# A change to a kernel

A Trainium2 kernel in raw Bass. Each change is traced through the code before it is run; then its result is given, and at the end why.

## The inputs

From the reference program:

~~~python
kernel_name = 'mk_gps_d1_gnn_r32_6d92fe'
~~~

The reference program's inputs, by name, type and shape:

~~~text
x: float32 [625, 1024]
src: int32 [10000]
dst: int32 [10000]
L0_gnn_W: float32 [4, 1024, 256]
L0_gnn_a_l: float32 [4, 256]
L0_gnn_a_r: float32 [4, 256]
L0_mix_w_qkv: float32 [1024, 3072]
L0_mix_w_o: float32 [1024, 1024]
L0_ffn_weight: float32 [1024, 1024]
L0_ffn_bias: float32 [1024]
~~~

## The kernel

This version passes the check below. Parts that the changes do not touch are left out, as marked.

~~~python
import concourse.bass as bass
from concourse import mybir
from contextlib import ExitStack
def gps_layer(nc, x, edges, a_lr, weights, ffn_weights, bias, out):
    f32, f32r, bf16 = mybir.dt.float32, mybir.dt.float32r, mybir.dt.bfloat16
    f16, i16, i32, fp8 = mybir.dt.float16, mybir.dt.int16, mybir.dt.int32, mybir.dt.float8e4
    ALU, ACT = mybir.AluOpType, mybir.ActivationFunctionType
    AX = mybir.AxisListType
    ds = bass.ds
    N, D = x.shape
    P = 125
    NT = N // P
    KT = D // 128
    HEADS, F = 4, 256
    CH = 512
    DK, PAIR = 64, 128
# ... lines 17 to 21 left out
    assert NT * P == N and ET * P == E
    SPART = (N + 2) // 3
# ... lines 24 to 27 left out
    TILES = UNITS * UT
    ULOAD = 4
    UPAD = (UNITS + ULOAD - 1) // ULOAD * ULOAD
    BATCH, TWO = 8, 2
    BG = BATCH // TWO
    NROUTE = ET // BATCH
    NOH = (TILES + BATCH - 1) // BATCH
    RSLOTS = 4
    OHSLOTS = 10
    CODE0 = 1024
    assert CODE0 + P * SPART < 0x7C00 and 2 * SPART <= 512 and NT == 5 and ET % BATCH == 0
    MAGIC = 12582912.0
    NEG = -1.0e38
    NEG_FLOOR = -4.0e37
    SLOPE, LN_EPS, DEN_EPS = 0.2, 1e-5, 1e-6
    Z_CH, KV_CH = 2, 4
    N1 = N // 2 // 2 * 2
    HALVES = [(slice(0, N1), slice(0, N1)), (slice(N1 - N % 2, N), slice(N1, N))]
    ELS = 4
    RQ = (Z_CH + KV_CH) * KT
    ZU = Z_CH * KT
    UPS = 2 * NT
# ... lines 50 to 55 stand in the diff
        AREA = 60480
        RAW, WHI, WLO = 126016, 134208, 142400
        KVO, CNT, MSK, ELB, GAT = 150592, 154752, 161024, 167296, 172320
        PHI, TERN, TMP, FRAW, IOTA, END = 174752, 184992, 193184, 203424, 207520, 209472
        ctx.enter_context(nc.sbuf_tensor("arena", [128, END], mybir.dt.uint8))
        def at(name, shape, dtype, offset):
            return nc.alloc_sbuf_tensor_at(name, shape, dtype, offset=base + offset)
        def sb(name, shape, dtype=f32):
            return ctx.enter_context(nc.sbuf_tensor(name, shape, dtype))
        x_sb = at("x_sb", [P, NT, D], f32, 0)
        act_hi = at("act_hi", [128, KT, N], f32r, 20480)
        act_lo = at("act_lo", [128, KT, N], f32r, 40480)
        z_parts = at("z_parts", [P, 4, NT, CH], f32r, AREA)
        z_hi, z_lo = [z_parts[:, 0], z_parts[:, 3]], [z_parts[:, 1], z_parts[:, 2]]
        k_sb = at("k_sb", [P, NT, CH], f32, AREA + 40960)
        v_sb = at("v_sb", [P, NT, HP, 2, DK + 1], f32, AREA + 51200)
        bucket_iota = at("bucket_iota", [P, NB, ET], f16, AREA)
        member = at("member", [P, NB * ET], f16, AREA + 2400)
        upto = at("upto", [P, 2 + NB * ET], i16, AREA + 4800)[:, 1:]
        place = at("place", [P, NB, ET], i16, AREA + 9632)
# ... lines 76 to 110 left out
        counts = at("counts", [P, NT, N], i16, CNT)
        no_edge = at("no_edge", [P, NT, N], bf16, MSK)
        el_rows = at("el_rows", [P, 2, N], f32, ELB)
        q_t = at("q_t", [128, NPAIR, N], f32, CNT)
        score = at("score", [P, 2, N], f32, GAT)
        exp_a = at("exp_a", [P, N], f32, GAT + 5024)
        exp_b = at("exp_b", [P, N], f32, GAT + 7552)
        prob = at("prob", [P, 2, N], f32, GAT + 10080)
        pt_hi = at("pt_hi", [P, NT, P], f32r, GAT + 15104)
        pt_lo = at("pt_lo", [P, NT, P], f32r, GAT + 17632)
        junk = [at("junk", [P, ELS, F], f32, AREA + 30720 + 5 * 5376), at("junk_late", [P, ELS, F], f32, FRAW)]
        normed = at("normed", [P, NT, D], f32, RAW)
        norm_t = at("norm_t", [128, KT, N], f32, 20480)
# ... lines 124 to 131 left out
        ident = sb("ident", [128, 128])
# ... lines 133 to 138 left out
        elr = sb("elr", [P, NT, 2 + HEADS])
        sm = sb("sm", [P, UPS, 6])
        ssum = sb("ssum", [P, UPS])
        rsum = sb("rsum", [P, UPS])
# ... lines 143 to 147 left out
        ps = ctx.enter_context(nc.psum_tensor("ps", [128, 8, 512], f32))
        pt_ps = ps[:, 5:8, :].rearrange("p b (c q) -> p (b c) q", q=128)
        AGG = 7
        def sem(name):
            return ctx.enter_context(nc.semaphore(name))
# ... lines 153 to 159 left out
        kv_zero = sem("kv_zero")
        edge, masks, totals, ranked = sem("edge"), sem("masks"), sem("totals"), sem("ranked")
        routes, route_used = sem("routes"), sem("route_used")
        slots, count_out = sem("slots"), sem("count_out")
        cols_p, cols_ps, cols_ready = sem("cols_p"), sem("cols_ps"), sem("cols_ready")
        oh_ready, oh_used = sem("oh_ready"), sem("oh_used")
        count_done = sem("count_done")
        bank_free = sem("bank_free")
        ln_s, ln_r, ln_std = sem("ln_s"), sem("ln_r"), sem("ln_std")
        row_mid, row_ready, row_t = sem("row_mid"), sem("row_ready"), sem("row_t")
        act_ready = sem("act_ready")
        up = sem("up")
        w_hi_ready, w_ready = sem("w_hi_ready"), sem("w_ready")
        w_lo_z, w_neg = sem("w_lo_z"), sem("w_neg")
        lo_in = [sem(f"lo_in{s}") for s in range(QUAD)]
        abs_in = [sem(f"abs_in{s}") for s in range(FABS)]
        buckets_in = sem("buckets_in")
        w_used = sem("w_used")
        proj_done = sem("proj_done")
# ... lines 179 to 185 stand in the diff
        pt_done, pt_hi_ready, pt_ready = sem("pt_done"), sem("pt_hi_ready"), sem("pt_ready")
        agg_done, agg_free = sem("agg_done"), sem("agg_free")
        rs = sem("rs")
        k_min, k_exp, k_ready = sem("k_min"), sem("k_exp"), sem("k_ready")
        q_done, q_min, q_exp, q_ready = sem("q_done"), sem("q_min"), sem("q_exp"), sem("q_ready")
        ones_v, kv_done, kv_free = sem("ones_v"), sem("kv_done"), sem("kv_free")
        f_abs, fscale, fs_ps = sem("f_abs"), sem("fscale"), sem("fs_ps")
        f_above, f_tern = sem("f_above"), sem("f_tern")
        num_done, at_den, at_rec, attn_ready = sem("num_done"), sem("at_den"), sem("at_rec"), sem("attn_ready")
        attn_t, attn_hi, attn_lo = sem("attn_t"), sem("attn_hi"), sem("attn_lo")
        wo_done, x1, normed_in = sem("wo_done"), sem("x1"), sem("normed_in")
        ln_b, ln_p = sem("ln_b"), sem("ln_p")
        gm, gm_ps = sem("gm"), sem("gm_ps")
        norm_ps, norm_out = sem("norm_ps"), sem("norm_out")
        held, quant, quant_ready = sem("held"), sem("quant"), sem("quant_ready")
        biased, ffn_done, y_ready, stored = sem("biased"), sem("ffn_done"), sem("y_ready"), sem("stored")
        LNB = 11
        KEPT = 3
        PARTS = [(0, CH), (CH, D)]
        LAST_PARTS = [(0, CH), (CH, CH + CH // 2), (CH + CH // 2, D)]
        NUNIT = HEADS * NT
# ... lines 207 to 212 stand in the diff
            return f_raw[:, u % FABS, :] if u % FABS < 2 else f_more[:, u % FABS - 2, :]
        def lo_count(n):
            return n // QUAD - (0 if n % QUAD >= DLOW % QUAD else 1)
        def row_ps(t, b):
            return ps[:, (5, 3)[t % 2] + b, :].rearrange("p (c q) -> p c q", q=128)[:, :, :P]
        def stream_q(i):
            return RQ + i if i < QUAD else RQ + QUAD + 2 * (i - QUAD) + 1
        def stream_o(i):
            return RQ + QUAD + 2 * i if i < NU - QUAD else RQ + NU + i
        NSTREAM = RQ + 2 * NU
        EARLY = RQ + QUAD
        PB = [3, 3, 2]
        def parts_of(t):
            return LAST_PARTS if t == NT - 1 else PARTS
        def part_bank(t, i):
            return 2 * (t % 2) + i
        def norm_bank(t, b):
            return ps[:, 4 + 2 * (t % 2) + b, :].rearrange("p (c q) -> p c q", q=128)[:, :, :P]
        def norm_part(t, b):
# ... lines 232 to 234 left out
        def _(sp):
            CUTS = [(0, P // 16 * 16), (P // 16 * 16, P)]
            for t in range(NT):
                if t == 1:
                    for lo, hi in CUTS:
                        sp.dma_start(edge_i[lo:hi, :, :], edges.rearrange("a (p t) -> p a t", p=P)[lo:hi, :, :])\
                          .then_inc(edges_in, 16)
                if 2 <= t <= 3:
                    for s in range(2 * t - 4, 2 * t - 2):
                        sp.dma_start(w_raw[:, s, :], weights[s]).then_inc(raw_in[s], 16)
                for lo, hi in CUTS:
                    sp.dma_start(x_sb[lo:hi, t, :], x[t * P + lo:t * P + hi, :]).then_inc(x_in[t], 16)
            def load_quad(q, split=False):
                for s in range(QUAD):
                    if not split:
                        sp.wait_ge(w_ready, q * QUAD + (s + 1 - QUAD))
                    elif isinstance(q, int) and (q - 1) * QUAD + s < DLOW:
                        sp.wait_ge(w_lo_z, s + 1)
                    else:
                        sp.wait_ge(w_neg, q * QUAD + (s + 1 - QUAD - DLOW))
                    sp.dma_start(w_raw[:, s, :], weights[ds(q * QUAD + s, 1)].rearrange("a p n -> p (a n)"))\
                      .then_inc(raw_in[s], 16)
            def load_abs(u):
                sp.dma_start(abs_home(u), ffn_weights[u]).then_inc(abs_in[u % FABS], 16)
            load_quad(1)
            for u in range(FABS):
                load_abs(u)
            for lo, hi in CUTS:
                sp.dma_start(alr_first[lo:hi].rearrange("p s a f -> p s (a f)"),
                             bass.AP(a_lr.tensor, 0, [[0, hi - lo], [D, 2], [1, CH]])).then_inc(alr_in, 16)
                sp.dma_start(alr_last[lo:hi, :], bass.AP(a_lr.tensor, 2 * D - F, [[0, hi - lo], [1, F]])).then_inc(alr_in, 16)
            QA = EARLY // QUAD + 1
            load_quad(2, split=True)
            for u in range(FABS, NU):
                sp.wait_ge(f_abs, u - FABS + 1)
                load_abs(u)
# ... lines 271 to 277 stand in the diff
                for s in range(2):
                    u = q * 2 + (s + 2 - 2 * QA)
                    sp.wait_ge(f_tern, u - 1)
                    sp.dma_start(f_raw[:, s, :], ffn_weights[ds(u, 1)].rearrange("a p n -> p (a n)"))\
                      .then_inc(f_in[s], 16)
            for u in range(2 + 2 * (NSTREAM // QUAD - QA), NU):
                sp.wait_ge(f_tern, u - 1)
                sp.dma_start(f_raw[:, u % 2, :], ffn_weights[u]).then_inc(f_in[u % 2], 16)
            sp.wait_ge(q_done, 1)
            for lo, hi in CUTS:
                sp.dma_start(bias_sb[lo:hi, :], bass.AP(bias.tensor, 0, [[0, hi - lo], [1, D]])).then_inc(bias_in, 16)
            for t in range(NT):
                for i, (lo, hi) in enumerate(parts_of(t)):
                    sp.wait_ge(y_ready, 2 * t + i + 1)
                    for r0, r1 in CUTS:
                        sp.dma_start(out[t * P + r0:t * P + r1, lo:hi], x_sb[r0:r1, t, lo:hi]).then_inc(stored, 16)
            sp.wait_ge(stored, 2 * 16 * (2 * NT + 1))
        @block.gpsimd
        def _(pool):
            pool.memset(zeros[:], 0.0).then_inc(zeros_in, 1)
# ... lines 298 to 301 left out
            pool.memset(ident[:], 0.0).then_inc(consts, 1)
            pool.wait_ge(consts, 4)
            pool.affine_select(out=ident[:], in_=ident[:], compare_op=ALU.not_equal, fill=1.0, base=0,
# ... lines 305 to 343 left out
            for t in range(NT):
# ... lines 345 to 347 left out
                for lo in range(0, D, D // 4):
                    sl = slice(lo, lo + D // 4)
                    pool.tensor_tensor(x_sb[:, t, sl], x_sb[:, t, sl], bias_sb[:, sl], ALU.add).then_inc(biased, 1)
        @block.scalar
        def _(act):
            def hi_unit(slot):
                act.activation(w_hi[:, slot, :], w_raw[:, slot, :], ACT.Copy).then_inc(w_hi_ready, 1)
# ... lines 355 to 363 left out
            def split_rows(t):
                for b in range(2):
                    act.wait_ge(row_t, 2 * t + b + 1)
                    act.activation(act_hi[:, 4 * b:4 * b + 4, t * P:(t + 1) * P], row_ps(t, b),
                                   ACT.Copy).then_inc(act_hi_in, 1)
# ... lines 369 to 395 left out
            def step_split(ci, k, q):
# ... lines 397 to 403 left out
                if not isinstance(ci, int) or ci * KT + k + QUAD >= DLOW:
                    act.activation(w_lo[:, s, :], w_raw[:, s, :], ACT.Copy, scale=-1.0).then_inc(w_neg, 1)
            def split_z(c, sources):
                for nt in range(NT):
                    act.wait_ge(bank_free, c * NT + (nt + 1))
                    act.activation(z_hi[c][:, nt, :], sources[:, nt, :], ACT.Copy).then_inc(z_hi_ready, 1)
                    if c == 0:
                        act.activation(z_lo[c][:, nt, :], sources[:, nt, :], ACT.Copy, scale=-1.0).then_inc(z_neg, 1)
            for k in range(KT - 1):
                step_split(0, k, k // QUAD + 1)
                for u in ((), (), (), (2, 3), (4,), (5, 6), (7,))[k]:
                    abs_of(u)
            for nt in range(NT):
                act.wait_ge(proj_done, nt + 1)
                act.wait_ge(z_used, nt + 1)
                act.activation(tmp[:, nt, :], ps[:P, nt, :], ACT.Copy).then_inc(bank_free, 1)
            step_split(0, KT - 1, 2)
            abs_of(8)
            for k in range(KT - 1):
                if k == QUAD:
                    act.wait_ge(route_used, NROUTE)
                    split_z(0, tmp)
                step_split(1, k, 2 + (k // QUAD + 1))
                for u in ((9, 10), (11, 12), (13, 14), (15,), (), (), ())[k]:
                    abs_of(u)
            z_late = z_lo[1].bitcast(f32)
            for nt in range(NT):
# ... lines 431 to 436 stand in the diff
            for b in range(3):
                n = min(2, NT - 2 * b)
                act.wait_ge(count_done, NT + b + 1)
                act.activation(counts[:, 2 * b:2 * b + n, 2 * SPART:],
                               ps[:P, NT + b, :n * SPART].rearrange("p (n s) -> p n s", s=SPART)[:, :, :N - 2 * SPART],
# ... lines 442 to 447 stand in the diff
                    act.wait_ge(proj_done, (j * 2 + Z_CH) * NT + (nt + 1))
                    act.wait_ge(k_ready, j * NT + (nt + 1))
                    act.wait_ge(z_lo_in, 16 * NT)
                    act.activation(tmp[:, nt, :], ps[:P, nt, :], ACT.Copy).then_inc(bank_free, 1)
            def exp_k(j, nt):
                act.wait_ge(k_min, j * NT + (nt + 1))
                act.activation(k_sb[:, nt, :], k_sb[:, nt, :], ACT.Exp).then_inc(k_exp, 1)
            def exps_of(u, un):
                b = u % 2
                act.wait_ge(st, un * 6 + 6)
                act.wait_ge(pr, un * 2 + 1)
                act.activation(exp_a[:], score[:, b, :], ACT.Exp, bias=sm[:, u, 2:3]).then_inc(exps, 1)
# ... lines 460 to 471 stand in the diff
                        act.wait_ge(agg_done, j * UPS + (u + 1))
                        act.activation(pt_hi[:], pt_ps[:P, 0:NT, :P], ACT.Copy).then_inc(pt_hi_ready, 1)
                        if u + 1 < UPS:
# ... lines 475 to 480 stand in the diff
                        for nt in range(NT):
                            act.wait_ge(proj_done, (j * 2 + (Z_CH + 1)) * NT + (nt + 1))
                            act.wait_ge(ones_v, 1)
                            act.wait_ge(kv_done, j * 2 + 1)
                            act.activation(v_sb[:, nt, :, :, 0:DK],
                                           ps[:P, nt, :].rearrange("p (r h f) -> p r h f", h=2, f=DK),
                                           ACT.Copy).then_inc(bank_free, 1)
                    ci = j * 2 + (Z_CH + g // KT)
                    step_split(ci, g % KT, ci * 2 + (g % KT // QUAD + 1))
            def hi_at(dst, pos):
                act.wait_ge(raw_in[pos % QUAD], 16 * (pos // QUAD + 1))
                act.activation(dst, w_raw[:, pos % QUAD, :], ACT.Copy).then_inc(w_hi_ready, 1)
            def hi_q(i):
                if i + QUAD < NU:
                    if i % 2 == 0:
                        act.wait_ge(w_used, (Z_CH + KV_CH) * (KT - 1) + i // 2 + 1)
                    else:
                        act.wait_ge(q_done, i + 1)
                    hi_at(w_hi[:, i % QUAD, :], stream_q(i + QUAD))
            def exp_q(r):
                for h, (_, kept) in enumerate(HALVES):
                    act.wait_ge(q_min, 2 * r + h + 1)
                    act.activation(q_t[:, r, kept], q_t[:, r, kept], ACT.Exp).then_inc(q_exp, 1)
            def attn_hi_part(t, b):
                act.wait_ge(attn_t, 2 * t + b + 1)
                act.activation(act_hi[:, 4 * b:4 * b + 4, t * P:(t + 1) * P],
                               ps[:, 4 + b, :].rearrange("p (c q) -> p c q", q=128)[:, :, :P],
                               ACT.Copy).then_inc(attn_hi, 1)
# ... lines 509 to 526 left out
            def copy_norm(t, b):
                act.wait_ge(norm_ps, 2 * t + b + 1)
                act.activation(norm_part(t, b), norm_bank(t, b), ACT.Copy).then_inc(norm_out, 1)
# ... lines 530 to 544 left out
            for t in range(NT):
                for b in range(2):
# ... lines 547 to 549 left out
                    act.activation(quant_t[:, t % 2, 4 * b:4 * b + 4, :P], level[:, t % 2, 4 * b:4 * b + 4, :],
                                   ACT.Copy, bias=-MAGIC).then_inc(quant_ready, 1)
        @block.vector
        def _(dve):
# ... lines 554 to 582 left out
            def members():
# ... lines 584 to 591 left out
                dve.tensor_tensor(member.rearrange("p (b e) -> p b e", e=ET), bucket_iota[:],
                                  edge_c.rearrange("p (o e) -> p o e", o=1).broadcast_to([P, NB, ET]),
# ... lines 594 to 609 left out
            def places():
# ... lines 611 to 624 left out
                dve.tensor_tensor(base_t[:], b[5].rearrange("p (b o) -> p b o", o=1).broadcast_to([P, NB, TWO]),
                                  b[3].rearrange("p (b o) -> p b o", o=1).broadcast_to([P, NB, TWO]),
                                  ALU.add).then_inc(ranked, 1)
                dve.wait_ge(ranked, 7)
                dve.tensor_tensor(place.rearrange("p b (e t) -> p b e t", t=TWO),
                                  upto[:, 1:].rearrange("p (b e t) -> p b e t", e=ET // TWO, t=TWO),
                                  base_t.rearrange("p b (o t) -> p b o t", o=1).broadcast_to([P, NB, ET // TWO, TWO]),
# ... lines 632 to 654 left out
            def route_onehots(i):
# ... lines 656 to 658 left out
                def of(t, n):
                    return t[:, BATCH * i:BATCH * (i + 1)].rearrange("p (g o t) -> p g o t", o=1, t=TWO).broadcast_to([P, BG, n, TWO])
                def counted(n):
                    return count_iota[:P, :n, :].rearrange("p (o n) t -> p o n t", o=1).broadcast_to([P, BG, n, TWO])
# ... lines 663 to 678 left out
            def count_onehots(i):
# ... lines 680 to 682 left out
                def of(t, n):
                    return t[:, BATCH * i:BATCH * i + TWO * g].rearrange("p (g o t) -> p g o t", o=1, t=TWO).broadcast_to([128, g, n, TWO])
                def counted(n):
                    return count_iota[:, :n, :].rearrange("p (o n) t -> p o n t", o=1).broadcast_to([128, g, n, TWO])
# ... lines 687 to 731 left out
            split_lo(4)
            codes()
            weight_lo(4)
            places()
            weight_lo(5)
            place_sums()
            unit_columns()
            weight_lo(6)
            dve.wait_ge(row_t, 2 * NT)
            dve.sem_inc(z_used, NT)
            dve.wait_ge(edge, 15)
            dve.wait_ge(ranked, 16)
            dve.wait_ge(consts, 6)
            for i in range(NROUTE):
                route_onehots(i)
                if i == 2:
                    unit_row()
            z_late = z_lo[1].bitcast(f32)
            def z_dots(c, nt, heads=(0, 1)):
# ... lines 751 to 759 stand in the diff
                            in1=alr[c][2 * side + a], op0=ALU.mult, op1=ALU.mult,
                            accum_out=elr[:, nt, col:col + 1]).then_inc(el, 1)
            def z_low(c, nt):
                dve.wait_ge(el, (c * NT + nt) * ELS + (ELS + 1))
                dve.wait_ge(z_hi_ready, c * NT + (nt + 1))
                dve.tensor_tensor(z_lo[c][:, nt, :], (tmp, z_late)[c][:, nt, :], z_hi[c][:, nt, :].bitcast(f32),
                                  ALU.subtract).then_inc(z_used, 1)
            def scale_of():
                dve.wait_ge(fs_ps, 1)
                dve.tensor_scalar(scales[:, 0:1], ps[:, 7, CH - 1:CH], 1.0 / (D * D), None, ALU.mult).then_inc(fscale, 1)
                dve.wait_ge(fscale, 2)
                dve.tensor_scalar(scales[:, 1:2], scales[:, 0:1], 0.5, None, ALU.mult).then_inc(fscale, 1)
                dve.tensor_scalar(scales[:, 2:3], scales[:, 0:1], -0.5, None, ALU.mult).then_inc(fscale, 1)
                dve.wait_ge(fscale, 4)
            dve.wait_ge(alr_in, 2 * 2 * 16)
            dve.sem_inc(el, 1)
            z_dots(0, 0)
            decode()
            for i in range(OHSLOTS):
                if i == FABS:
                    dve.wait_ge(f_abs, NU)
# ... lines 781 to 789 stand in the diff
            dve.sem_inc(k_ready, NT)
            dve.memset(v_sb[:, :, :, :, DK:DK + 1], 1.0).then_inc(ones_v, 1)
            dve.sem_inc(pr, 1)
            def phi_min(j, nt):
                dve.wait_ge(bank_free, (j * 2 + Z_CH) * NT + (nt + 1))
                dve.tensor_scalar(k_sb[:, nt, :], tmp[:, nt, :], 0.0, None, ALU.min).then_inc(k_min, 1)
            def phi_end(j, nt):
                dve.wait_ge(k_exp, j * NT + (nt + 1))
                dve.scalar_tensor_tensor(k_sb[:, nt, :], tmp[:, nt, :], 1.0, k_sb[:, nt, :],
                                         ALU.add, ALU.max).then_inc(k_ready, 1)
            def scores(u, j):
                a, dt = unit(u)
                un = j * UPS + u
                er = sm[:, u, 5:6]
                s0 = un * 6
                dve.tensor_scalar(er, elr[:, dt, ds(j * 2 + (2 + a), 1)], 0.0, None, ALU.add).then_inc(st, 1)
                dve.tensor_tensor_reduce(
                    out=score[:, u % 2, :], in0=no_edge[:, dt, :N],
                    in1=el_rows[:, a, :], scale=1.0, scalar=2 * NEG,
                    op0=ALU.add, op1=ALU.max, accum_out=sm[:, u, 0:1]).then_inc(st, 1)
# ... lines 810 to 818 left out
            def probs(u, j):
                a, dt = unit(u)
                un = j * UPS + u
                dve.wait_ge(exps, un * 2 + 2)
                dve.tensor_tensor(exp_a[:], exp_a[:], exp_b[:], ALU.max).then_inc(pr, 1)
                dve.wait_ge(pr, un * 2 + 2)
                dve.tensor_tensor_reduce(out=prob[:, u % 2, :], in0=exp_a[:], in1=counts[:, dt, :N], scale=1.0,
                                         scalar=0.0, op0=ALU.mult, op1=ALU.add,
                                         accum_out=ssum[:, u:u + 1]).then_inc(pr, 1)
            def take(u, j):
                un = j * UPS + u
                dve.wait_ge(pt_hi_ready, un + 1)
                dve.tensor_tensor(pt_lo[:], pt_ps[:P, 0:NT, :P], pt_hi[:].bitcast(f32),
                                  ALU.subtract).then_inc(pt_ready, 1)
            def add_gat(u, j):
                a, dt = unit(u)
                un = j * UPS + u
                dve.tensor_scalar(rsum[:, u:u + 1], ssum[:, u:u + 1], 1e-30, None, ALU.max).then_inc(rs, 1)
                dve.wait_ge(rs, un * 2 + 1)
                dve.reciprocal(rsum[:, u:u + 1], rsum[:, u:u + 1]).then_inc(rs, 1)
                dve.wait_ge(rs, un * 2 + 2)
                dve.wait_ge(agg_done, un + 2)
                cols = ds(j * 2 * F + a * F, F)
                dve.scalar_tensor_tensor(x_sb[:, dt, cols], ps[:P, AGG, :F], rsum[:, u:u + 1],
# ... lines 843 to 853 stand in the diff
                    for nt in range(NT):
                        z_low(1, nt)
                for u in range(UPS):
# ... lines 857 to 862 stand in the diff
                        probs(u + 1, j)
# ... lines 864 to 871 stand in the diff
                        z_dots(1, nt, [a])
                for b in range(2):
                    dve.wait_ge(kv_done, j * 2 + (b + 2))
                    dve.wait_ge(kv_zero, 1)
                    for h in range(2):
                        rws = slice(h * DK, (h + 1) * DK)
                        src = ps[rws, 5 + b, :2 * (DK + 1)].rearrange("p (r f) -> p r f", f=DK + 1)
                        dst = kv_blocks[rws, ds(j * HP + 2 * b, 2), :]
                        dve.tensor_copy(dst[:, :, h * DK:(h + 1) * DK], src[:, :, :DK]).then_inc(kv_free, 1)
                        dve.tensor_copy(dst[:, :, PAIR + h:PAIR + h + 1], src[:, :, DK:DK + 1]).then_inc(kv_free, 1)
            def ternary(u):
                b, c, k = u % 2, u // KT, u % KT
                dve.wait_ge(f_in[b], 16 * (u // 2 + 1))
                if u >= 2:
                    dve.wait_ge(f_tern, u - 1)
                dve.tensor_scalar(above[:, b, :], f_raw[:, b, :], scales[:, 1:2], None, ALU.is_gt,
                                  saturate=False).then_inc(f_above, 1)
                dve.wait_ge(f_above, u + 1)
                dve.scalar_tensor_tensor(tern[:, k, c * CH:(c + 1) * CH], f_raw[:, b, :], scales[:, 2:3],
                                         above[:, b, :], ALU.is_lt, ALU.subtract,
                                         saturate=False).then_inc(f_tern, 1)
            def attention(t, parts):
# ... lines 894 to 898 left out
                    dve.wait_ge(at_den, 3 * t + b + 1)
                    dve.reciprocal(den_of(t, b), den_of(t, b)).then_inc(at_rec, 1)
                for b in parts:
                    dve.wait_ge(at_rec, 3 * t + b + 1)
                    if t >= 2 and b == 0:
                        dve.wait_ge(attn_t, 2 * (t - 1))
                    src, dv, n = num_of(b), den_of(t, b), PB[b]
                    dst = rows[:, t % 2, 3 * b * PAIR:(3 * b + n) * PAIR].rearrange("p (r f) -> p r f", f=PAIR)
                    for h in range(2):
                        dve.tensor_tensor(dst[:, :, h * DK:(h + 1) * DK], src[:, :, h * DK:(h + 1) * DK],
                                          dv[:, :, h:h + 1].broadcast_to([P, n, DK]), ALU.mult).then_inc(attn_ready, 1)
            def num_of(b):
                return ps[:P, 7 - b, :PB[b] * (PAIR + 2)].rearrange("p (r f) -> p r f", f=PAIR + 2)
            def den_of(t, b):
                return den[:, t % 2, 6 * b:6 * b + 2 * PB[b]].rearrange("p (r h) -> p r h", h=2)
            def attn_split(t, b):
                dve.wait_ge(attn_hi, 2 * t + b + 1)
                sl = (slice(None), slice(4 * b, 4 * b + 4), slice(t * P, (t + 1) * P))
                dve.tensor_tensor(act_lo[sl], ps[:, 4 + b, :].rearrange("p (c q) -> p c q", q=128)[:, :, :P],
                                  act_hi[sl].bitcast(f32), ALU.subtract).then_inc(attn_lo, 1)
# ... lines 919 to 924 stand in the diff
                if r == NPAIR - 1:
                    attn_split(0, 0)
                if r == 4:
                    attention(0, [0])
                elif r == 6:
                    attention(0, [1])
                for h, (_, kept) in enumerate(HALVES):
                    dve.wait_ge(q_done, 2 * r + h + 1)
                    dve.tensor_scalar(q_t[:, r, kept], q_ps(r, h), 0.0, None,
                                      ALU.min).then_inc(q_min, 1)
                if 0 < r < NPAIR - 1:
                    ternary(2 * r)
                for h, (_, kept) in enumerate(HALVES):
                    dve.wait_ge(q_exp, 2 * r + h + 1)
                    dve.scalar_tensor_tensor(q_t[:, r, kept], q_ps(r, h), 1.0,
                                             q_t[:, r, kept], ALU.add, ALU.max).then_inc(q_ready, 1)
                if r == 0:
                    scale_of()
                    ternary(0)
                if r < NPAIR - 1:
                    ternary(2 * r + 1)
            def minimum(t, i):
                lo, hi = parts_of(t)[i]
                dve.tensor_reduce(extremes[:, t, 2 * i + 1:2 * i + 2], x_sb[:, t, lo:hi], axis=AX.X,
                                  op=ALU.min).then_inc(x1, 1)
            def second_ln(t):
                parts = parts_of(t)
                n, c = LNB * t, ln[:, t, :]
                piece = min(hi - lo for lo, hi in parts)
                for i, (lo, hi) in enumerate(parts):
                    p = 2 * t + i
                    dve.wait_ge(wo_done, p + 1)
                    dve.tensor_tensor_reduce(out=x_sb[:, t, lo:hi], in0=ps[:P, part_bank(t, i), :hi - lo],
                                             in1=x_sb[:, t, lo:hi], scale=1.0, scalar=-3.0e38,
# ... lines 959 to 961 left out
                    for at_ in range(lo, hi, piece):
                        last = dve.bn_stats(bn[:, at_ // piece, :], x_sb[:, t, at_:at_ + piece])
                        last.then_inc(x1 if at_ + piece == hi else ln_p, 1)
# ... lines 965 to 1025 left out
            def finish(t):
                dve.wait_ge(biased, 4 * (t + 1))
                for i, (lo, hi) in enumerate(parts_of(t)):
                    dve.wait_ge(ffn_done, 2 * t + i + 1)
                    dve.scalar_tensor_tensor(x_sb[:, t, lo:hi], ps[:P, part_bank(t, i), :hi - lo],
                                             scales[:P, 5:6], x_sb[:, t, lo:hi],
# ... lines 1032 to 1045 left out
        def _(pe):
            def three_pass(dst, a, b, first, last):
                pe.matmul(dst, a[0], b[0], start=first, stop=False)
                pe.matmul(dst, a[0], b[1], start=False, stop=False)
                return pe.matmul(dst, a[1], b[0], start=False, stop=last)
            def keep_clock(n, bank=5):
                for _ in range(n):
                    pe.matmul(ps[:P, bank, :], zeros[:, :P], zeros[:], start=True, stop=True)
            def row_transposes(t):
                pe.wait_ge(row_ready, t + 1)
                for b in range(2):
                    if t >= 2:
                        pe.wait_ge(act_ready, 2 * (t - 2) + b + 1)
                    for c in range(4):
                        last = pe.transpose(row_ps(t, b)[:, c, :],
                                            rows[:, t % 2, (4 * b + c) * 128:(4 * b + c + 1) * 128], ident[:P, :P])
                    last.then_inc(row_t, 1)
            def route(i):
                slot = i % RSLOTS
                pe.wait_ge(routes, 3 * i + 3)
                for j in range(BATCH):
                    g, t = j // TWO, j % TWO
                    last = pe.matmul(ps[:, 7, :TILES], route_p[:, slot, g, :, t], route_c[:, slot, g, :, t],
                                     start=i == 0 and j == 0, stop=i == NROUTE - 1 and j == BATCH - 1)
                last.then_inc(route_used, 1)
            def load_units(g):
                return nc.values_load_multi_w_load_instructions(
                    unit_col[0:1, ULOAD * g:ULOAD * (g + 1)], engines=[mybir.EngineType.PE],
                    min_val=0, max_val=7 * 512 + SPART,
                    skip_runtime_bounds_check_because="the last bucket's hop is zero")[1]
# ... lines 1076 to 1078 left out
            def first_steps(nt, ks=range(QUAD)):
                pe.wait_ge(act_ready, 2 * nt + 1)
                rws = slice(nt * P, (nt + 1) * P)
                for k in ks:
                    if nt == 0:
                        pe.wait_ge(w_ready, k + 1)
                    last = three_pass(ps[:P, nt, :], (act_hi[:, k, rws], act_lo[:, k, rws]),
                                      (w_hi[:, k, :], w_lo[:, k, :]), k == 0, False)
                    if nt == NT - 1:
                        last.then_inc(w_used, 1)
# ... lines 1089 to 1100 left out
            def step(ci, k, unit_no, slot, lows, amid=None):
# ... lines 1102 to 1106 left out
                for nt in range(NT):
# ... lines 1108 to 1112 left out
                    last = three_pass(ps[:P, nt, :], (act_hi[:, k, rws], act_lo[:, k, rws]),
                                      (w_hi[:, slot, :], w_lo[:, slot, :]), k == 0, k == KT - 1)
                    if k == KT - 1:
                        last.then_inc(proj_done, 1)
                    if nt == 1 and amid is not None:
                        route(amid)
                if k < KT - 1:
                    last.then_inc(w_used, 1)
            for k in range(QUAD, KT):
# ... lines 1122 to 1124 left out
                if k == QUAD + 1:
                    pe.wait_ge(cols_p, 1)
                    pe.matmul(ps[:1, 6, :UPAD], unit_at_p[:UPAD], ident[:UPAD, :UPAD], start=True, stop=True).then_inc(cols_ps, 1)
# ... lines 1128 to 1143 left out
            for u in range(UNITS):
                if u % ULOAD == 0 and u // ULOAD >= KT - 1:
                    unit_at += load_units(u // ULOAD)
                for i in range(u * UT, (u + 1) * UT):
# ... lines 1148 to 1150 left out
                    last = pe.matmul(flat[:, ds(unit_at[u], SPART)], onehot_d[slot][:, g, :, t], onehot_s[slot][:, g, :, t],
                                     start=False, stop=False)
                    if i % BATCH == BATCH - 1:
                        last.then_inc(oh_used, 1)
                unit_at[u] = None
            for b in range(8):
                pe.matmul(ps[:P, b, :2], zeros[:, :P], zeros[:, :2], start=False, stop=True).then_inc(count_done, 1)
            pe.sem_inc(kv_done, 1)
            pe.sem_inc(agg_done, 1)
            pe.sem_inc(agg_free, 1)
            pe.sem_inc(kv_free, 1)
            with pe.Fori(0, 2) as j:
                for g in range(2 * KT):
                    u = UNIT_STEPS.index(g) if g in UNIT_STEPS else None
                    if u is not None:
                        a, dt = unit(u)
                        un = j * UPS + u
                        pe.wait_ge(pr, un * 2 + 3)
                        for s in range(NT):
                            last = pe.transpose(pt_ps[:P, s, :P], prob[:, u % 2, s * P:(s + 1) * P], ident[:P, :P])
                        last.then_inc(pt_done, 1)
                    ci = j * 2 + (Z_CH + g // KT)
# ... lines 1173 to 1189 stand in the diff
                            pe.wait_ge(z_lo_in, 16 * NT)
                        pe.wait_ge(agg_free, un + 1)
                        for s in range(NT):
                            high, low = [z_parts[:, i, s, a * F:(a + 1) * F].rearrange("p o f -> p (o f)")
                                         for i in (ds(j * 3, 1), ds(j + 1, 1))]
                            last = three_pass(ps[:P, AGG, :F], (pt_hi[:, s, :], pt_lo[:, s, :]),
                                              (high, low), s == 0, s == NT - 1)
                        last.then_inc(agg_done, 1)
                pe.wait_ge(bank_free, (j * 2 + (Z_CH + 1)) * NT + NT)
                pe.wait_ge(k_ready, j * NT + 2 * NT)
                for b in range(2):
                    for r in range(2):
                        pr_ = 2 * b + r
                        for nt in range(NT):
                            for h in range(2):
                                col = pr_ * PAIR + h * DK
                                last = pe.matmul(ps[h * DK:(h + 1) * DK, 5 + b, r * (DK + 1):(r + 1) * (DK + 1)],
                                                 k_sb[:, nt, col:col + DK], v_sb[:, nt, pr_, h, :],
                                                 start=nt == 0, stop=nt == NT - 1)
                    last.then_inc(kv_done, 1)
            def numerator(t, b):
# ... lines 1211 to 1214 left out
                for r in range(3 * b, 3 * b + PB[b]):
# ... lines 1216 to 1220 left out
                    last = pe.matmul(ps[:P, 7 - b, i * (PAIR + 2):(i + 1) * (PAIR + 2)],
                                     q_t[:, r, t * P:(t + 1) * P], kv_blocks[:, r, :], start=True, stop=True)
                last.then_inc(num_done, 1)
            def attn_transposes(t, b):
# ... lines 1225 to 1227 left out
                for c in range(4):
                    last = pe.transpose(ps[:, 4 + b, c * 128:c * 128 + P],
                                        rows[:, t % 2, (4 * b + c) * 128:(4 * b + c + 1) * 128], ident[:P, :P])
                last.then_inc(attn_t, 1)
            for i in range(NU):
# ... lines 1233 to 1238 left out
                for c in range(4):
                    k = 4 * (i % 2) + c
                    blk = slice(c * 128, (c + 1) * 128)
                    for h, (cols, _) in enumerate(HALVES):
                        if k == 0 and r >= 2:
                            pe.wait_ge(q_ready, 2 * (r - 2) + h + 1)
                        last = three_pass(ps[:, 2 * (r % 2) + h, :cols.stop - cols.start],
                                          (w_hi[:, slot, blk], w_lo[:, slot, blk]),
                                          (act_hi[:, k, cols], act_lo[:, k, cols]), k == 0, k == KT - 1)
                        if k == KT - 1:
                            last.then_inc(q_done, 1)
                if i % 2 == 0:
                    last.then_inc(w_used, 1)
# ... lines 1252 to 1254 left out
                elif i == 8:
                    pe.wait_ge(kv_free, 2 * 8 + 1)
                    pe.wait_ge(agg_free, NUNIT + 1)
# ... lines 1258 to 1262 left out
            def product(t, i, k0, k1):
                lo, hi = parts_of(t)[i]
                for k in range(k0, k1):
                    if t == 0:
                        pe.wait_ge(w_ready, stream_o(lo // CH * KT + k) + 1)
# ... lines 1268 to 1275 left out
                    last = three_pass(ps[:P, part_bank(t, i), :hi - lo], (act_hi[:, k, rws], act_lo[:, k, rws]),
                                      (wo_hi[:, k, lo:hi], wo_lo[:, k, lo:hi]), k == 0, k == KT - 1)
                if k1 == KT:
                    last.then_inc(wo_done, 1)
# ... lines 1280 to 1305 left out
            def norm_transposes(t):
                for b in range(2):
# ... lines 1308 to 1310 left out
                    for c in range(4):
                        last = pe.transpose(norm_bank(t, b)[:, c, :],
                                            normed[:, t, (4 * b + c) * 128:(4 * b + c + 1) * 128], ident[:P, :P])
                    last.then_inc(norm_ps, 1)
# ... lines 1315 to 1319 left out
            pe.matmul(ps[:, 3, :P], amax[:, NT - 1:NT].broadcast_to([P, 128]), ident[:P, :P],
# ... lines 1321 to 1324 left out
            def ffn(t, i, k0, k1):
                lo, hi = parts_of(t)[i]
                if t >= 2 and k0 == 0:
                    pe.wait_ge(y_ready, 2 * (t - 2) + i + 1)
                for k in range(k0, k1):
                    if k % H == 0:
                        pe.wait_ge(quant_ready, 2 * t + k // H + 1)
                    last = pe.matmul(ps[:P, part_bank(t, i), :hi - lo], quant_t[:, t % 2, k, :P],
                                     tern[:, k, lo:hi], start=k == 0, stop=k == KT - 1)
                if k1 == KT:
                    last.then_inc(ffn_done, 1)
# ... lines 1336 to 1372 left out
def kernel(x, src, dst, L0_gnn_W, L0_gnn_a_l, L0_gnn_a_r, L0_mix_w_qkv, L0_mix_w_o, L0_ffn_weight, L0_ffn_bias):
# ... lines 1374 to 1382 left out
    args = [nc.dram_tensor(k, v.shape, mybir.dt.from_np(v.dtype), kind="ExternalInput").ap()
            for k, v in arrays.items()]
    out = nc.dram_tensor("out_0", x.shape, mybir.dt.float32, kind="ExternalOutput").ap()
# ... lines 1386 to 1388 left out
~~~

## The check

Each version is built for the chip and then run in the instruction-level simulator with its race detector on. The run must end, and the outputs must be finite and agree with the reference within bounds. A version can fail by a data race, a semaphore race, a deadlock, NaN or inf, wrong values, a read of memory that it has not written, or a refusal by the build. The simulator fills memory that was never written with NaN and refuses most reads of bytes that still belong to an earlier tile.

## Change 1, to the kernel above

~~~diff
--- before.py
+++ after.py
@@ -50,6 +50,7 @@
     NU = D // CH * KT
     FABS = 8
     DLOW = QUAD + 3
+    el_line = nc.dram_tensor("el_line", [2, N], f32).ap()
     ctx = ExitStack()
     with ctx:
         base = (nc.sbuf_base + 31) // 32 * 32
@@ -179,7 +180,8 @@
         z_hi_ready, z_used = sem("z_hi_ready"), sem("z_used")
         z_neg, z_lo_in = sem("z_neg"), sem("z_lo_in")
         el = sem("el")
-        el_ps, el_free = sem("el_ps"), sem("el_free")
+        el_out = [sem("el_out0"), sem("el_out1")]
+        el_in = [sem("el_in0"), sem("el_in1")]
         st = sem("st")
         exps = sem("exps")
         pr = sem("pr")
@@ -207,6 +209,7 @@
         UNIT_STEPS = [5, 6, 7, 9, 10, 11, 12, 13, 14, 15]
         PHI_UNIT = UNIT_STEPS.index(KT + 1)
         EL_STEP = 1
+        LATE = {0: 2, 1: 2, 2: 1, 3: 0, 8: 2, 9: 3}
         def unit(u):
             return u // NT, u % NT
         def abs_home(u):
@@ -271,7 +274,7 @@
             with sp.Fori(3, QA) as q:
                 load_quad(q, split=True)
             for s in range(2):
-                sp.wait_ge(el_ps, 2 * 2)
+                sp.wait_ge(el_in[1], 2 * 32)
                 sp.dma_start(f_raw[:, s, :], ffn_weights[s]).then_inc(f_in[s], 16)
             with sp.Fori(QA, NSTREAM // QUAD) as q:
                 load_quad(q)
@@ -431,6 +434,16 @@
                 act.wait_ge(proj_done, NT + (nt + 1))
                 act.activation(z_late[:, nt, :], ps[:P, nt, :], ACT.Copy).then_inc(bank_free, 1)
             step_split(1, KT - 1, 4)
+            def scores_out(a):
+                for lo, hi in ((0, P // 16 * 16), (P // 16 * 16, P)):
+                    act.dma_start(el_line[a].rearrange("(s p) -> p s", p=P)[lo:hi, :], elr[lo:hi, :, a],
+                                  allow_slow_non_contiguous=True).then_inc(el_out[a], 16)
+            def scores_in(a):
+                for lo, hi in ((0, P // 16 * 16), (P // 16 * 16, P)):
+                    act.dma_start(el_rows[lo:hi, a, :], bass.AP(el_line.tensor, a * N, [[0, hi - lo], [1, N]]))\
+                       .then_inc(el_in[a], 16)
+            act.wait_ge(el, NT * ELS + 1)
+            scores_out(0)
             for nt in range(NT):
                 act.wait_ge(count_done, nt + 1)
                 act.activation(counts[:, nt, :2 * SPART], ps[:P, nt, :2 * SPART], ACT.Copy).then_inc(count_out, 1)
@@ -442,6 +455,8 @@
                                ACT.Copy).then_inc(count_out, 1)
             act.dma_start(alr_late[:, :2, :], bass.AP(a_lr.tensor, CH, [[0, P], [F, 2], [1, F]])).then_inc(alr_late_in, 16)
             act.dma_start(alr_late[:, 2, :], bass.AP(a_lr.tensor, D + CH, [[0, P], [1, F]])).then_inc(alr_late_in, 16)
+            act.wait_ge(el_out[0], 32)
+            scores_in(0)
             split_z(1, z_late)
             def copy_k(j):
                 for nt in range(NT):
@@ -460,12 +475,14 @@
                 act.activation(exp_b[:], score[:, b, :], ACT.Exp, bias=sm[:, u, 3:4], scale=SLOPE).then_inc(exps, 1)
             with act.Fori(0, 2) as j:
                 for g in range(2 * KT):
+                    if g == EL_STEP:
+                        act.wait_ge(el, j * (NT * ELS) + (NT * ELS + 1))
+                        scores_out(1)
                     if g == EL_STEP + 1:
-                        act.wait_ge(el_ps, j * 2 + 2)
-                        for a in range(2):
-                            act.activation(el_rows[:, a, :].rearrange("p (c q) -> p c q", q=P),
-                                           pt_ps[:P, a * NT:(a + 1) * NT, :P], ACT.Copy).then_inc(el_free, 1)
                         exps_of(0, j * UPS)
+                    if g == EL_STEP + 5:
+                        act.wait_ge(el_out[1], j * 32 + 32)
+                        scores_in(1)
                     if g in UNIT_STEPS:
                         u = UNIT_STEPS.index(g)
                         act.wait_ge(pt_done, j * UPS + (u + 1))
@@ -475,6 +492,12 @@
                             exps_of(u + 1, j * UPS + (u + 1))
                         if PHI_UNIT <= u < PHI_UNIT + NT:
                             exp_k(j, u - PHI_UNIT)
+                    if g == KT + 2:
+                        act.wait_ge(el, NT * ELS + (1 + 2 * NT))
+                        scores_out(0)
+                    if g == 2 * KT - 2:
+                        act.wait_ge(el_out[0], j * 32 + 64)
+                        scores_in(0)
                     if g == KT - 1:
                         copy_k(j)
                     elif g == 2 * KT - 1:
@@ -751,9 +774,9 @@
                 src = (tmp, z_late)[c]
                 for a in heads:
                     for side in range(2):
-                        if a == 0 and side == 0:
+                        if side == 0 and (a == 0 or c == 1):
                             dve.wait_ge(bank_free, c * NT + (nt + 1))
-                            dve.wait_ge(el, (c * NT + nt) * ELS + 1)
+                            dve.wait_ge(el, nt * ELS + 1 if c == 0 else NT * ELS + 2 * (a * NT + nt) + 1)
                         col = a if side == 0 else 2 + 2 * c + a
                         dve.scalar_tensor_tensor(
                             out=junk[c][:, 2 * a + side, :], in0=src[:, nt, a * F:(a + 1) * F], scalar=1.0,
@@ -781,9 +804,9 @@
                 count_onehots(i)
             for nt in range(1, NT - 1):
                 z_dots(0, nt)
+            z_dots(0, NT - 1)
             for i in range(OHSLOTS, NOH):
                 count_onehots(i)
-            z_dots(0, NT - 1)
             dve.wait_ge(count_out, 8)
             dve.tensor_scalar(no_edge[:], counts[:], 0.0, NEG, ALU.is_equal, ALU.mult).then_inc(up, 1)
             dve.wait_ge(el, NT * ELS + 1)
@@ -843,11 +866,11 @@
                                          x_sb[:, dt, cols], ALU.mult, ALU.add).then_inc(agg_free, 1)
             for j in range(2):
                 dve.wait_ge(up, 1)
-                dve.wait_ge(el_free, j * 2 + 2)
+                dve.wait_ge(el_in[0], (j + 1) * 32)
                 scores(0, j)
                 scores(1, j)
                 probs(0, j)
-                late = [(nt, a) for nt in range(NT) for a in range(2)]
+                late = [(nt, a) for a in range(2) for nt in range(NT)]
                 if j == 0:
                     dve.wait_ge(alr_late_in, 2 * 16)
                 else:
@@ -857,6 +880,8 @@
                     take(u, j)
                     if PHI_UNIT <= u < PHI_UNIT + NT:
                         phi_min(j, u - PHI_UNIT)
+                    if u + 2 == NT:
+                        dve.wait_ge(el_in[1], (j + 1) * 32)
                     if u + 2 < UPS:
                         scores(u + 2, j)
                     if u + 1 < UPS:
@@ -864,8 +889,8 @@
                     if PHI_UNIT < u <= PHI_UNIT + NT:
                         phi_end(j, u - PHI_UNIT - 1)
                     elif j == 0:
-                        nt, a = late.pop(0)
-                        z_dots(1, nt, [a])
+                        for nt, a in [late.pop(0) for _ in range(LATE[u])]:
+                            z_dots(1, nt, [a])
                     add_gat(u, j)
                 if j == 0:
                     for nt, a in late:
@@ -919,6 +944,7 @@
             def q_ps(r, h):
                 cols, kept = HALVES[h]
                 return ps[:, 2 * (r % 2) + h, kept.start - cols.start:kept.stop - cols.start]
+            dve.wait_ge(el_in[0], 3 * 32)
             dve.wait_ge(f_abs, NU)
             dve.reduce_sum(abs_sum[:, NU:NU + 1], abs_sum[:, :NU], axis=AX.X).then_inc(fscale, 1)
             for r in range(NPAIR):
@@ -1173,17 +1199,8 @@
                     step(ci, g % KT, ci * KT + (g % KT + 1), g % QUAD, j * (2 * KT // QUAD) + lo_count(Z_CH * KT + g))
                     if g == EL_STEP:
                         pe.wait_ge(count_out, 8)
-                        pe.wait_ge(el, j * (NT * ELS) + (NT * ELS + 1))
-                        for a in range(2):
-                            if a == 0:
-                                pe.wait_ge(kv_free, j * 8 + 1)
-                            else:
-                                pe.wait_ge(agg_free, j * UPS + 1)
-                            for s in range(NT):
-                                last = pe.matmul(pt_ps[:P, a * NT + s, :P],
-                                                 elr[:, s, a:a + 1].broadcast_to([P, P]), ident[:P, :P],
-                                                 start=True, stop=True)
-                            last.then_inc(el_ps, 1)
+                        pe.wait_ge(kv_free, j * 8 + 1)
+                        pe.wait_ge(agg_free, j * UPS + 1)
                     if u is not None:
                         pe.wait_ge(pt_ready, un + 1)
                         if u == 0:
~~~

### Trace

1. The hunks, in order.
 - New DRAM tensor `el_line` [2, N] f32.
 - Semaphores `el_ps`/`el_free` become `el_out[0..1]`/`el_in[0..1]`.
 - A table `LATE`.
 - SP's f_raw load waits `el_in[1]` ≥ 64 instead of `el_ps` ≥ 4.
 - ScalarE gains `scores_out`/`scores_in` (DMA elr→el_line→el_rows) before the loop and at g = 1, 6, 10, 14; its PSUM copy into el_rows goes.
 - `z_dots` wait formula changes; `z_dots(0, NT-1)` moves ahead of the later one-hots.
 - VectorE waits `el_in`, and `late` becomes a-major with `LATE[u]` pops.
 - VectorE waits `el_in[0]` ≥ 96 before the q phase.
 - The TensorE el matmuls into banks 5-7 go; two waits stay.

2. Sizes. P = 125 and NT = 5, so N = 625. KT is 8 (D = 1024), since UNIT_STEPS runs to 15 = 2*KT-1. PHI_UNIT = index(9) = 3. EL_STEP = 1, UPS = 10, ELS = 4.

3. Layout of the round trip. `el_line[a].rearrange("(s p) -> p s", p=P)` puts elr[p, s, a] at s*125+p. The removed matmul put elr[p, s] at column s*P+p of el_rows. The readback `bass.AP(el_line.tensor, a * N, [[0, hi - lo], [1, N]])` broadcasts 625 contiguous floats to each partition. The cuts 0..112 and 112..125 cover all rows on both trips. Values match, and every DRAM word is written before it is read.

4. Legality. Both DMAs issue from ScalarE's queue with f32 on both sides, and SBUF and DRAM are the only memories. The store has 4-byte runs, [112, 5] and [13, 5], far below the descriptor bound. The SBUF partition comes from dim 0 only. The flag names the slow pattern explicitly; the Trainium skill does not list builder flags, so nothing here counts against it.

5. el counts. `dve.sem_inc(el, 1)`, then 4 per z_dots(0, nt), gives 21. For c = 1 the order is a = 0, nt 0..4, then a = 1, two increments each. The wait `NT * ELS + 2 * (a * NT + nt) + 1` gives 21, 23, ..., 29 for a = 0, and 31, ..., 39 for a = 1. Each equals the count of prior increments, so junk[1] and elr have no unordered reuse. For c = 0, `nt * ELS + 1` is the old value.

6. Does `LATE` cover all ten pairs? With j = 0, the elif runs for u outside 4..8: u = 0, 1, 2, 3, 9. Pops are 2+2+1+0+3 = 8. LATE[8] is never used, because u = 8 takes `phi_end`. Two pairs, (3,1) and (4,1), remain, and `if j == 0: for nt, a in late:` takes them. No KeyError and no pop from an empty list. After u = 2 all of a = 0 is done, with el = 31; at the end el = 41. z_low(1, 4) wants (5+4)*4+5 = 41, which is met.

7. Can the early `act.wait_ge(el, NT * ELS + 1)` deadlock? It now comes before ScalarE's count copies. VectorE reaches z_dots(0, 4) after one-hots 0..9, which fill the ten slots for the first time, after `f_abs` ≥ NU (given by ScalarE's earlier abs_of) and bank_free ≥ 5 (earlier as well). The moved line is what keeps this free: in its old place it followed one-hots that wait for reused slots. decode's body is left out, but it already stood before z_dots 1..3, and ScalarE passed `route_used` much earlier. No cycle is shown.

8. First use, j = 0. el_out[0] reaches 32, then scores_in(0) fills el_rows[:, 0], and VectorE waits el_in[0] ≥ 32 before scores(0). What held the ELB bytes before? If one-hots did, ScalarE has waited count_done 8 by then, as issuing follows the b-loop. Closed.

9. Row 1, j = 0. At g = 1 el ≥ 21, store; at g = 6 el_out[1] ≥ 32, load. VectorE waits el_in[1] ≥ 32 at u = 3, before scores(5), the first reader with a = 1. ScalarE's g = 6 lies before the g = 9 that take(3) needs, so no cycle forms.

10. Can z_dots(1) overwrite elr columns still being read? Column 0: its store finished before el_in[0] ≥ 32. Column 1: the first c = 1, a = 1 write is at u = 9, after the el_in[1] ≥ 32 wait of u = 3, which implies el_out[1] = 32. Column 0 or 4 writes at u = 0 may run beside the store of column 1, but these are different 4-byte words. The g = 10 store of column 0 and the a = 1 writes are different words too.

11. Row 0 for j = 1. At g = 10 `act.wait_ge(el, 31)`: VectorE finishes a = 0 after u = 2, needing ScalarE only up to g = 7. At g = 14 el_out[0] ≥ 64, then scores_in(0) rewrites el_rows[:, 0]. Its readers, scores 0..4, are finished: exps_of waited `st` through u = 9 by then. el_line[0]'s earlier read is finished through VectorE's el_in[0] wait and the later `st`. VectorE's j = 1 wait is el_in[0] ≥ 64.

12. Row 1 for j = 1. At g = 1 el ≥ 41: the leftover z_dots follow add_gat(9, 0), which needs TensorE's g = 15 aggregation, and that needs only ScalarE's j = 0 work. Met. At g = 6 el_out[1] ≥ 64, then the load; the el_rows[:, 1] readers of j = 0 are covered by `st`. The earlier el_line[1] read is ordered through VectorE's u = 3 wait.

13. Same-engine read after write: scores(u, 1) reads elr columns 4 and 5, which the Vector engine page says needs a semaphore. el_free once implied el ≥ 41. Now el_in[0] ≥ 64 implies el ≥ 31, which includes column 4. Column 5 is first read by scores(5, 1), after el_in[1] ≥ 64, which implies el ≥ 41. Closed.

14. The third row-0 load (j = 1, g = 14) is redundant, but writes el_rows while q_t will cover those bytes: q_t spans CNT 154752 to 174752 if NPAIR is 8, and ELB is 167296. `dve.wait_ge(el_in[0], 3 * 32)` precedes the first q_t write, and ScalarE's exp_q follows q_min. el_in[1] was already waited at 64. Closed.

15. Semaphore meeting. The DMA page says a count is trustworthy only when full. Each wait (32, 64, 96) needs both pieces of every round issued so far, and each next round is issued only after the previous count was observed, directly for el_out and through `st` for el_in. No increment of a later round can fill an earlier wait.

16. SP. f_raw shares FRAW with junk[1]. el_in[1] ≥ 64 implies el ≥ 41, so junk is finished. Is it too late for weights? If QUAD is 4, QA = 52//4+1 = 14 and quads 3..13 load before this wait, covering every loop step. No cycle.

17. TensorE. With the matmuls gone, the first pt_ps write is at g = 5. At g = 1 it has waited count_out 8, kv_free j*8+1 and agg_free j*UPS+1, so banks 5-7 are free. It later orders on z_lo via pt_ready after take, which follows z_low in VectorE's queue. The removed el wait guarded only elr.

18. Weighing. The riskiest access is the redundant third load into el_rows under q_t, closed by `dve.wait_ge(el_in[0], 3 * 32)`; next is elr column 1 against its store, closed by the wait at `u + 2 == NT`. What is left is a checker coarser than words on elr, or a builder rule on the 4-byte DMA; neither is shown. A pass is forecast.

Verdict before the run: it passes the check (chance of passing: 84 in 100).

### Result

The version passed the check.

## Why change 1 passed

A near version failed with a data race:

~~~text
RaceCondition: Single-core race (core 0)
WRITE(q_t_114) without proper synchronization with prior op WRITE(el_rows_113) that updates el_in0 to 80, but this WRITE only waited on el_in0 >= 64. The prior op is SDMA packets on HWDGE queue of Activation (qActDynamicHW) engines 0,1,2,3,4,5,6,7,8,9,10,11,12,13,14,15 (#20 on engine 0).
Prior Instruction I-1150 : ACT DMACopy wait:S[el_out0]>=R[Activation_tmp_1147] out=[dt.float32@el_rows_113_set:[[1250, 112], [1, 625]]] in=[dt.float32@el_line_set:[[0, 112], [1, 625]]] queue=qActDynamicHW mode=Copy oob_is_err=True cce_op=AluOpType.bypass single_packet=False ant_dge_precooked=True  update:S[el_in0]+=16
[cut]
~~~

From that version to this one:

~~~diff
--- before.py
+++ after.py
@@ -945,4 +945,5 @@
                 cols, kept = HALVES[h]
                 return ps[:, 2 * (r % 2) + h, kept.start - cols.start:kept.stop - cols.start]
+            dve.wait_ge(el_in[0], 3 * 32)
             dve.wait_ge(f_abs, NU)
             dve.reduce_sum(abs_sum[:, NU:NU + 1], abs_sum[:, :NU], axis=AX.X).then_inc(fscale, 1)
~~~

The easiest place to break is the last refill of row 0. At `if g == 2 * KT - 2` ScalarE runs `scores_in(0)` in both trips of `act.Fori(0, 2)`. With the load before the loop that makes three rounds of 32 on `el_in[0]`. VectorE's waits `(j + 1) * 32` cover only 32 and 64, since no scores need the third round.

The third load still writes `el_rows`, and the q phase reuses those bytes. `q_t` starts at CNT = 154752 with 2500 bytes per pair, so row 0 at ELB, 167296 to 169796, lies under `q_t[:, 5]` and `q_t[:, 6]`. The first writer of `q_t` is VectorE's `tensor_scalar` minimum.

The near version lacked `dve.wait_ge(el_in[0], 3 * 32)`. Its message names WRITE(q_t_114) against the el_rows_113 write of I-1150, which brings `el_in0` to 80 (64 + 16, the 112-partition piece), while the writer had waited only for 64. Waiting for 96 covers that piece and the 13-partition one; ScalarE's Exp on `q_t` follows through `q_min`.

The rule comes from the message and the DMA page: a wait for a DMA's full completion count orders a later write to that DMA's destination, and here nothing else ordered it. Whether the overlap would show on a chip is not run.

The trace in hindsight. The forecast was right. Step 14 decided it: it found the redundant third load, placed it under `q_t` (154752 + 8 × 2500 = 174752) and closed it with the 96 wait, the very line the near version lacked. Recounted and holding: `el` at 21, 31 and 41, eight pops of `LATE` with two pairs left, and 32, 64 and 96 on `el_in[0]`. Step 7's remark that the moved line keeps the early wait free is unsupported, because part of the count loop is left out. Steps 8 and 16 were conditional on unprinted lines (what held ELB, QUAD = 4). The pass settles, for the checker, the doubts about `elr` granularity and the 4-byte DMA.

To carry over. When a DMA refill sits in a loop whose last trip loads data nobody reads, count its rounds against the consumer's waits, and check that whatever later reuses the destination bytes waits for the final round's full count.
